# A change to a kernel

A Trainium2 kernel in raw Bass. Each change is traced through the code before it is run; then its result is given, and at the end why.

## The kernel

This version passes the check below. Parts that the changes do not touch are left out, as marked.

~~~python
from contextlib import ExitStack
import numpy as np
import concourse.bass as bass
from concourse import mybir
ALU = mybir.AluOpType
ACT = mybir.ActivationFunctionType
AX_X = mybir.AxisListType.X
F32 = mybir.dt.float32
F32R = mybir.dt.float32r
P = 128
MASKED = -1e30
class Shapes:
# ... lines 13 to 45 left out
def xattn_ffn_kernel(nc, x, ctx_1024, Wk, Wv, bv, Wq, bq, Wo, bo,
# ... lines 47 to 49 left out
    D = sh.d
    NT, KT, TAIL, NKEYS = sh.tiles, sh.ktiles, sh.tail, sh.keys
    DEPTH = wqkv.shape[0]
    INNER = wqkv.shape[2] // 3
    HD = q_scale.shape[1]
    H = INNER // HD
    HID = sh.hid
    WIN = HD
# ... lines 58 to 60 left out
    PAIRS = NT // 2
    HALVES = 2
    UNITS = PAIRS * HALVES
    HK = KT // HALVES
# ... lines 65 to 70 left out
    G = 2
    NG = (HK + G) // G
# ... lines 73 to 85 left out
    def merges_at(u):
        if u == UNITS - 1:
            return PAIRS - 1
        return u // HALVES - 1 if u and u % HALVES == 0 else None
# ... lines 90 to 95 left out
    for u in range(UNITS):
        for g in range(NG):
            if g in exp_late:
                exps.append((u, *exp_late[g]))
            if g in exp_steps and u + 1 < UNITS:
                exps.append((u + 1, *exp_steps[g]))
    exp_at = {e: i for i, e in enumerate(exps)}
    RING = 4
    N_UNITS = DEPTH * NT
    GT = 4
    NG_F = NT // GT
# ... lines 107 to 112 stand in the diff
        def sb(name, shape, dt=F32, stack=ctx):
            return stack.enter_context(nc.sbuf_tensor(name, shape, dt))
        psum = ctx.enter_context(nc.psum_tensor("psum", [P, 8, 512], F32))
        x_sb = sb("x_sb", [P, NT, D])
        y_sb = [sb(f"y{l}", [P, NT, D]) for l in range(DEPTH)]
        mat = sb("mat", [P, 3, P])
        ident, down, edge = mat[:, 0, :], mat[:, 1, :], mat[:, 2, :]
        stats = sb("stats", [P, NT, 6])
        mv = sb("mv", [P, NT, 2])
        rstd = sb("rstd", [P, NT, 1])
        minus_half = sb("minus_half", [P, 2 * H])
        first = ExitStack()
        with first:
            a = lambda name, shape, dt=F32: sb(name, shape, dt, first)
            keyT = a("keyT", [P, 2, NKEYS], F32R)
            qh = a("qh", [P, 2, NT * P], F32R)
            qT = a("qT", [P, NT * P])
            w4 = a("w4", [P, 4, D])
            S0 = a("S0", [P, 2, hkeys[-1]])
            EARLY = 4 * (2 * NKEYS + 3 * NT * P + 4 * D + 2 * hkeys[-1])
# ... lines 133 to 149 left out
            oh = a("oh", [P, HALVES, 2, D])
            mmin = a("mmin", [P, 2])
            al = a("al", [P, HALVES, 2])
# ... lines 153 to 159 left out
        def f(name, shape, dt=F32):
            taken_bytes[0] += 4 * int(np.prod(shape[1:]))
            return sb(name, shape, dt, second)
        wqkv_sb = f("wqkv_sb", [P, DEPTH, 3 * INNER])
        rotl = f("rotl", [P, DEPTH, NT, 2, 2, HD])
        sc_b = f("sc_b", [P, 2, DEPTH, HD])
        mask = f("mask", [P, 2, WIN + P])
        mask_r = f("mask_r", [P, 2, WIN + P], F32R)
# ... lines 168 to 174 stand in the diff
        ra = f("ra", [P, 2, 2, H, HD])
        rb = f("rb", [P, 2, H, HD])
        ss = f("ss", [P, 2 * H])
        rinv = f("rinv", [P, 2, 2 * H])
        r8 = f("r8", [P, 3, H])
        kn = f("kn", [P, H, HD])
        qTh = f("qTh", [P, 2, H // 2, P])
        v_sb = f("v_sb", [P, VS, INNER])
        assert taken_bytes[0] <= EARLY, (taken_bytes[0], EARLY)
        hT = [hT0, f("hT1", [P, WIN + NT * P + 4])]
        wo_sb = f("wo_sb", [P, DEPTH, INNER // P, D])
# ... lines 186 to 192 stand in the diff
        nb = f("nb", [P, 2, H])
        z = f("z", [P, 2, H])
        rz = f("rz", [P, H])
        prob = f("prob", [P, 2, H // 2, WIN + P])
        ptA = f("ptA", [P, 2, H // 2, P])
        ptB = f("ptB", [WIN, 2, H // 2, WIN])
        o_sb = f("o_sb", [P, H, HD])
        oT = f("oT", [P, INNER // P, P])
        y1 = [f(f"yatt{l}", [P, NT, D]) for l in range(DEPTH)]
# ... lines 202 to 209 left out
        gl = f("gl", [P, NBLK, GT * P])
        mid = f("mid", [P, NBLK, GT * P])
        assert taken_bytes[0] <= LATE
        ld_x, ld_w, ld_t, ld_m, ld_b = (sem(s) for s in ("ld_x", "ld_w", "ld_t", "ld_m", "ld_b"))
        LOADS = 5
        ld_c = [sem(f"ld_c{i}") for i in range(LOADS)]
        ld_s, ld_bq = sem("ld_s"), sem("ld_bq")
        stored = sem("stored")
        norm_parts = [slice(0, NT // 2), slice(NT // 2, NT), slice(0, NT - 2), slice(NT - 2, NT)]
        ld_qkv, ld_g, ld_k, ld_wo, ld_f = (sem(s) for s in ("ld_qkv", "ld_g", "ld_k", "ld_wo", "ld_f"))
        half_set = sem("half_set")
        dve_link, act_link, pool_link = sem("dve_link"), sem("act_link"), sem("pool_link")
        var_ready, rstd_ready, xn_ready = sem("var_ready"), sem("rstd_ready"), sem("xn_ready")
        pre_pe, pre_act = sem("pre_pe"), sem("pre_act")
        q_low, bvr_ready, bias_made = sem("q_low"), sem("bvr_ready"), sem("bias_made")
        x_turned, x_moved, q_made, q_high = sem("x_turned"), sem("x_moved"), sem("q_made"), sem("q_high")
        ct_ready, ct_high, ct_low = sem("ct_ready"), sem("ct_high"), sem("ct_low")
        vh_ready, vl_ready = sem("vh_ready"), sem("vl_ready")
        scores_ready, scores_moved = sem("scores_ready"), sem("scores_moved")
        max_ready, prob_ready = sem("max_ready"), sem("prob_ready")
        ring_ready, high_ready, ring_done = sem("ring_ready"), sem("high_ready"), sem("ring_done")
        pv_done, accb_ready, acc_read = sem("pv_done"), sem("accb_ready"), sem("acc_read")
        alpha_in, alpha_ready = sem("alpha_in"), sem("alpha_ready")
# ... lines 233 to 238 stand in the diff
        f_vp = [sem(f"f_vp{i}") for i in range(VS)]
        f_sq, f_ss, f_rinv, f_rab, f_rsum, f_kn, f_r8 = (
            sem(s) for s in ("f_sq", "f_ss", "f_rinv", "f_rab", "f_rsum", "f_kn", "f_r8"))
        f_qT, f_kT, f_qT_moved, f_kT_moved = (sem(s) for s in ("f_qT", "f_kT", "f_qT_moved", "f_kT_moved"))
        a_s, a_nb, a_p, a_t, a_tb, a_tA, a_tB, a_o, a_on, a_oT, a_oTm, a_wo, a_y1 = (
            sem(s) for s in ("a_s", "a_nb", "a_p", "a_t", "a_tb", "a_tA", "a_tB", "a_o", "a_on", "a_oT", "a_oTm",
                             "a_wo", "a_y1"))
        m_left = sem("m_left")
        m_sh, m_h2, m_var, m_rs, m_hn, m_hT, m_h2T, m_w1, m_gelu, m_mid, m_w2, m_y = (
            sem(s) for s in ("m_sh", "m_h2", "m_var", "m_rs", "m_hn", "m_hT", "m_h2T", "m_w1", "m_gelu",
# ... lines 249 to 254 left out
        FFN_LOADS = 2 + DEPTH * (3 * NBLK + 2)
        G_LOADS = 3 * DEPTH
        @block.sync
        def _(sp):
            sp.dma_start(x_sb[:, :, :], x_tok).then_inc(ld_x, 16)
            sp.dma_start(ident, mats[:, 0, :]).then_inc(ld_m, 16)
# ... lines 261 to 263 left out
            def load_weight(i, w):
                sp.dma_start(w4[:, i, :], w).then_inc(ld_w, 16)
# ... lines 266 to 269 left out
            sp.dma_start(bqc[:, :], bq.rearrange("(p a) -> p a", a=1)).then_inc(ld_bq, 16)
            load_weight(2, Wv)
            load_context(1)
            sp.dma_start(bvc[:, :], bv.rearrange("(p a) -> p a", a=1)).then_inc(ld_b, 16)
            sp.dma_start(bob[:, :], bo.rearrange("(a d) -> a d", a=1).broadcast_to([P, D])).then_inc(ld_b, 16)
            for i in range(2, LOADS):
                load_context(i)
            sp.dma_start(rawt[0:TAIL, :], ctx_1024[0, KT * P:NKEYS, :]).then_inc(ld_t, 16)
            sp.dma_start(mat[:, 1:3, :], mats[:, 1:3, :]).then_inc(ld_s, 16)
            sp.wait_ge(scores_ready, UNITS * 2 * CH)
            sp.dma_start(wqkv_sb[:, :, :], wqkv.rearrange("l p n -> p l n")).then_inc(ld_qkv, 16)
            for l in range(DEPTH):
                sp.dma_start(rotl[:, l, :, :, :, :],
                             rot_tab.rearrange("p t (c k d) -> p t c k d", c=2, k=2)).then_inc(ld_g, 16)
                for i, s in enumerate((q_scale, k_scale)):
                    sp.dma_start(sc_b[:, i, l, :], s[l:l + 1, :].broadcast_to([P, HD])).then_inc(ld_g, 16)
            sp.dma_start(mask[:, :, :], mask_tab).then_inc(ld_k, 16)
            sp.wait_ge(pv_done, UNITS * NG)
            sp.dma_start(wo_sb[:, :, :, :], wo.rearrange("l (c p) n -> p l c n", p=P)).then_inc(ld_wo, 16)
# ... lines 289 to 301 stand in the diff
                    sp.wait_ge(a_o, 2 * (n - VS + 2))
                sp.dma_start(v_prev[:, n % VS, :], v_sb[WIN:2 * WIN, n % VS, :]).then_inc(f_vp[n % VS], 16)
            for g in range(NT // GT):
                sp.wait_ge(x_out, g + 1)
                sp.dma_start(out_tok[:, g * GT:(g + 1) * GT, :], x_sb[:, g * GT:(g + 1) * GT, :]).then_inc(stored, 16)
            sp.wait_ge(stored, 16 * (NT // GT))
# ... lines 308 to 311 left out
        def cross_tensor(pe):
# ... lines 313 to 354 left out
            def scores(u, j, c):
# ... lines 356 to 360 left out
                rows = slice((2 * p + j) * P, (2 * p + j + 1) * P)
# ... lines 362 to 382 left out
            def weigh(u, g):
# ... lines 384 to 397 left out
                m.then_inc(pv_done, 1)
# ... lines 399 to 411 left out
            for u in range(UNITS):
                for g in range(NG):
                    turn(u, g)
                    if u and g == 3:
                        output(u - 1)
# ... lines 417 to 432 stand in the diff
                weigh(u, NG - 2)
                weigh(u, NG - 1)
        def last_output(pe):
            pe.wait_ge(acc_read, UNITS)
# ... lines 437 to 439 left out
        def place(n):
            return divmod(n, NT)
        def is_unit(n):
            return 0 <= n < N_UNITS
        def group_from(n, lag):
            m = n - lag
            return m // GT - 1 if m > 0 and m % GT == 0 and m // GT - 1 < DEPTH * NG_F else None
# ... lines 447 to 458 stand in the diff
                front.append(("shift", group_from(n, 0)))
        fat = {e: i for i, e in enumerate(front)}
        taken = {"yT": f_hT, "q": f_q_moved, "k": f_k_moved, "v": f_v_moved, "qT": f_qT_moved, "kT": f_kT_moved,
                 "w2": m_y, "hn": m_h2T, "shift": m_h2}
        def front_bank(kind, n):
            return fat[kind, n] % 2
        def enter_front(pe, kind, n):
            i = fat[kind, n]
            if i >= 2:
                before, m = front[i - 2]
                pe.wait_ge(taken[before], m + 1)
            return psum[:, i % 2, :]
# ... lines 471 to 477 stand in the diff
            pe.transpose(b[:, 0:P], y_sb[l][:, t, :], ident).then_inc(f_yT, 1)
        def project(pe, n):
            l, t = place(n)
            if n == 0:
                pe.wait_ge(ld_qkv, 16)
            pe.wait_ge(f_hT, n + 1)
            h = hT[l][:, WIN + t * P:WIN + (t + 1) * P]
            for i, (kind, made) in enumerate((("q", f_q), ("k", f_k), ("v", f_v))):
                b = enter_front(pe, kind, n)
                pe.matmul(b[:, 0:INNER], h, wqkv_sb[:, l, i * INNER:(i + 1) * INNER], start=True, stop=True)\
                  .then_inc(made, 1)
        def turn_qk(pe, n):
            pe.wait_ge(f_rsum, n + 1)
            b = enter_front(pe, "qT", n)
            for a_ in range(H // 2):
                m = pe.transpose(b[:, a_ * P:(a_ + 1) * P],
                                 ra[:, n % 2, 0, 2 * a_:2 * a_ + 2, :].rearrange("p h d -> p (h d)"), ident)
# ... lines 495 to 503 left out
        def att_scores(pe, n, hg):
# ... lines 505 to 514 left out
            for b in range(2):
                rows = slice(b * HD, (b + 1) * HD)
# ... lines 517 to 535 left out
        def att_weigh(pe, n, hg):
# ... lines 537 to 545 left out
            elif hg == 0:
                pe.wait_ge(accb_ready, UNITS)
            for e in range(H // 2):
# ... lines 549 to 551 left out
                if t:
                    m = pe.matmul(psum[0:WIN, 7, hd * HD:(hd + 1) * HD], ptB[:, hg, e, :],
                                  v_prev[:, (n - 1) % VS, hd * HD:(hd + 1) * HD], start=False, stop=True,
                                  skip_group_check=True)
# ... lines 556 to 576 left out
        def shift(pe, k):
            l, g = divmod(k, NG_F)
            if k == 0:
                pe.wait_ge(ld_f, 16 * FFN_LOADS)
# ... lines 581 to 596 left out
        def hidden(pe, k):
            l = k // NG_F
            pe.wait_ge(m_h2T, k + 1)
            done = min((k + 1) * GT + 2, N_UNITS)
            pe.wait_ge(a_on, done)
            pe.wait_ge(a_y1, min(done, (k + 1) * GT + 1))
            for i, (kind, b) in enumerate(wborder):
                if i >= 2:
                    pe.wait_ge(m_gelu if kind else m_mid, k * NBLK + b)
                c0, w = blk[b]
                pe.matmul(psum[0:w, 6 + i % 2, :], wbsb[:, l, kind * HID + c0:kind * HID + c0 + w],
                          h2T[:, :], start=True, stop=True).then_inc(m_w1, 1)
        def feed_out(pe, k):
            l = k // NG_F
            pe.wait_ge(m_mid, (k + 1) * NBLK)
            bank = enter_front(pe, "w2", k)
# ... lines 613 to 648 stand in the diff
                    out_proj(pe, n - 1)
                if is_unit(n):
                    att_weigh(pe, n, 0)
                    att_weigh(pe, n, 1)
                if group_from(n, 0) is not None:
                    shift(pe, group_from(n, 0))
        @block.scalar
        def _(act):
# ... lines 657 to 666 left out
            def values_high(i):
                if i < LOADS:
                    act.wait_ge(ld_c[i], 16)
                    ts = slice(i * piece, (i + 1) * piece)
                    act.copy(vals[:, 0, ts, :], raw[:, ts, :]).then_inc(vh_ready, 1)
# ... lines 672 to 693 left out
            def high(u, g):
                act.wait_ge(ring_ready, at["T", u, g] + 1)
                k = u * NG + g
                if k >= RING:
                    act.wait_ge(pv_done, k - RING + 1)
                tiles = group(u % HALVES, g)
                rows = tiles[0][1]
# ... lines 701 to 717 left out
            def acc_b(u):
                act.wait_ge(pv_done, (u + 1) * NG)
# ... lines 720 to 722 left out
            def alphas(p):
                act.wait_ge(alpha_in, p + 1)
                act.activation(al[:, :, :], al[:, :, :], ACT.Exp).then_inc(alpha_ready, 1)
            def key_move(n):
                act.wait_ge(f_k, n + 1)
                if n:
                    act.wait_ge(f_rab, n)
                act.copy(qk[:, 1, :, :], psum[:, front_bank("k", n), :].rearrange("p (h d) -> p h d", h=H))\
                   .then_inc(f_k_moved, 1)
            def squares(n):
# ... lines 733 to 736 left out
                act.activation(sq[:, :, :], qk[:, :, :, :].rearrange("p k h d -> p (k h) d"), ACT.Square).then_inc(f_sq, 1)
            def qk_turned(n):
# ... lines 739 to 745 left out
                if n >= NT:
                    act.wait_ge(a_s, 2 * min(n - NT + 2, NT))
# ... lines 748 to 783 left out
            def hn_turned(k):
                l = k // NG_F
                act.wait_ge(m_hT, k + 1)
                if k:
                    act.wait_ge(m_w1, 2 * NBLK * k)
                act.activation(h2T[:, :], psum[:, front_bank("hn", k), :], ACT.Identity, bias=lnc[:, 1, l:l + 1],
                               scale=lnc[:, 0, l:l + 1]).then_inc(m_h2T, 1)
            def gates(k):
                l = k // NG_F
                if k:
                    act.wait_ge(m_mid, k * NBLK)
                for b, (c0, w) in enumerate(blk):
                    act.wait_ge(m_w1, 2 * NBLK * k + 2 * b + 1)
# ... lines 797 to 800 left out
            for u in range(UNITS):
                for g in range(NG):
                    high(u, g)
                    if g in exp_late:
# ... lines 805 to 832 stand in the diff
                    turned_a(n, 0)
                if is_unit(n + 1):
# ... lines 835 to 840 stand in the diff
                    squares(n + 2)
                if group_from(n, 0) is not None:
                    shifted(group_from(n, 0))
        @block.gpsimd
        def _(pool):
# ... lines 846 to 850 left out
            powers(0, norm_parts[0])
            powers(1, norm_parts[1])
            for i in range(LOADS):
                ts = slice(i * piece, (i + 1) * piece)
                pool.wait_ge(vh_ready, i + 1)
                pool.tensor_tensor(vals[:, 1, ts, :], raw[:, ts, :], vals[:, 0, ts, :].bitcast(F32), ALU.subtract)\
# ... lines 857 to 865 left out
            hh = HD // 2
            for l in range(DEPTH):
                for k in range(2):
                    r = rotl[:, l, :, 0, k, :]
                    m = pool.tensor_tensor(r, r, sc_b[:, k, l, :].unsqueeze(1).broadcast_to([P, NT, HD]), ALU.mult)
                    for e in range(2):
                        r = rotl[:, l, :, 1, k, e * hh:(e + 1) * hh]
                        m = pool.tensor_tensor(r, r, sc_b[:, k, l, (1 - e) * hh:(2 - e) * hh].unsqueeze(1)
                                               .broadcast_to([P, NT, hh]), ALU.mult)
                m.then_inc(rot_ready, 1)
            def rotate(n):
                pool.wait_ge(f_rab, n + 1)
                pool.tensor_tensor(ra[:, n % 2, :, :, :], ra[:, n % 2, :, :, :], rb[:, :, :, :], ALU.add).then_inc(f_rsum, 1)
                pool.wait_ge(f_ss, n + 1)
                if n >= 2:
                    pool.wait_ge(f_kn, n - 1)
                pool.tensor_tensor(rinv[:, n % 2, :], ss[:, :], minus_half[:, :], ALU.pow).then_inc(f_rinv, 1)
            def left_half(k):
# ... lines 884 to 887 left out
                pool.tensor_copy(h2[:, :, 0:HD], y1[l][:, g * GT:(g + 1) * GT, 0:HD]).then_inc(m_left, 1)
                pool.wait_ge(m_var, k + 1)
                pool.tensor_tensor(frs[:, :], fve[:, :], minus_half[:, 0:GT], ALU.pow).then_inc(m_rs, 1)
            for n in range(-2, LAST_STEP):
# ... lines 892 to 897 stand in the diff
        @block.vector
        def _(dve):
            links = [0]
            def link(ins):
# ... lines 902 to 920 stand in the diff
            def context_low(i):
                c0, w = 512 * i, min(512, NKEYS - 512 * i)
                dve.wait_ge(ct_high, i + 1)
                dve.tensor_tensor(keyT[:, 1, c0:c0 + w], psum[:, 4 + i % 4, 0:w], keyT[:, 0, c0:c0 + w].bitcast(F32),
                                  ALU.subtract).then_inc(ct_low, 1)
            def query_low(b):
                cols = slice(b * 512, (b + 1) * 512)
                dve.wait_ge(q_high, b + 1)
                dve.scalar_tensor_tensor(qh[:, 1, cols], psum[:, b, :], bqk, qh[:, 0, cols].bitcast(F32),
                                         ALU.add, ALU.subtract).then_inc(q_low, 1)
            dve.wait_ge(ld_x, 16)
            norm_stats(0)
            norm_stats(1)
            dve.wait_ge(ld_b, 32)
            dve.tensor_copy(bvr[:, :], bvc[:, 0:1].broadcast_to([P, P])).then_inc(bvr_ready, 1)
            normalise(0).then_inc(xn_ready, 1)
            context_low(0)
            normalise(1).then_inc(xn_ready, 1)
            dve.wait_ge(pre_act, 2)
            dve.tensor_tensor(bob[:, :], psum[:, 1, D:2 * D], bob[:, :], ALU.add).then_inc(bias_made, 1)
# ... lines 941 to 947 left out
            def move_scores(u, j, c):
# ... lines 949 to 955 left out
                if u >= HALVES:
                    dve.wait_ge(ring_done, at["T", u - HALVES, NG - 1] + 1)
# ... lines 958 to 969 left out
                if c == CH - 1:
                    link(dve.tensor_reduce(nmax[:, u, j:j + 1], cmax[:, u, j, :], AX_X, ALU.max))
                    dve.tensor_scalar(nmax[:, u, j:j + 1], nmax[:, u, j:j + 1], -1.0, None, ALU.mult).then_inc(max_ready, 1)
# ... lines 973 to 987 left out
            def acc_a(u):
# ... lines 989 to 992 left out
                dve.tensor_tensor(uT[:, :], psum[:, 6, 256:512], uT[:, :], ALU.add).then_inc(acc_read, 1)
            def move_output(u):
# ... lines 995 to 1002 left out
                dve.wait_ge(moved, at["O", u, 0] + 1 if u < UNITS - 1 else 1)
            def merge_in(p):
# ... lines 1005 to 1007 left out
                link(dve.tensor_tensor(mmin[:, :], nmax[:, u0, :], nmax[:, u1, :], ALU.min))
                for h, u in ((0, u0), (1, u1)):
                    m = dve.tensor_tensor(al[:, h, :], mmin[:, :], nmax[:, u, :], ALU.subtract)
                m.then_inc(alpha_in, 1)
            def merge_weights(p):
                u0, u1 = HALVES * p, HALVES * p + 1
                dve.wait_ge(alpha_ready, p + 1)
                for h, u in ((0, u0), (1, u1)):
                    dve.wait_ge(prob_ready, exp_at[u, 1, CH - 1] + 1)
                    m = dve.tensor_reduce(zs[:, h, :], zpart[:, u, :, :], AX_X, ALU.add)
                link(m)
                link(dve.tensor_tensor(zs[:, :, :], zs[:, :, :], al[:, :, :], ALU.mult))
                link(dve.tensor_tensor(zt[:, :], zs[:, 0, :], zs[:, 1, :], ALU.add))
                link(dve.reciprocal(zt[:, :], zt[:, :]))
# ... lines 1022 to 1034 stand in the diff
            def h_turn(n):
                l, t = place(n)
                dve.wait_ge(f_yT, n + 1)
                c = WIN + t * P
                dve.tensor_copy(hT[l][0:HD, c:c + P], psum[0:HD, front_bank("yT", n), 0:P])
                dve.tensor_copy(hT[l][HD:D, c + 1:c + 1 + P], psum[HD:D, front_bank("yT", n), 0:P]).then_inc(f_hT, 1)
            def query_move(n):
                dve.wait_ge(f_q, n + 1)
                if n:
                    dve.wait_ge(f_sq, n)
                dve.tensor_copy(qk[:, 0, :, :], psum[:, front_bank("q", n), :].rearrange("p (h d) -> p h d", h=H))\
                   .then_inc(f_q_moved, 1)
            def value_move(n):
                dve.wait_ge(f_v, n + 1)
                if n >= VS:
# ... lines 1050 to 1056 stand in the diff
                dve.wait_ge(f_q_moved, n + 1)
                dve.wait_ge(f_k_moved, n + 1)
                if n:
# ... lines 1060 to 1084 stand in the diff
                dve.tensor_tensor(kn[:, :, :], ra[:, n % 2, 1, :, :],
                                  rinv[:, n % 2, H:2 * H].unsqueeze(2).broadcast_to([P, H, HD]), ALU.mult).then_inc(f_kn, 1)
            def maxima(n, hg):
                i = 2 * n + hg
                dve.wait_ge(a_s, i + 1)
                q = H // 2
                if i >= 4:
                    dve.wait_ge(a_p, i - 3)
                link(dve.tensor_reduce(mx[:, hg * q:(hg + 1) * q].rearrange("p (e b) -> p b e", b=2),
                                       psum[:, 2 + 2 * hg:4 + 2 * hg, 0:2 * (WIN + P)].rearrange("p a (h k) -> p a h k", h=2),
                                       AX_X, ALU.max))
                dve.wait_ge(f_r8, n + 1)
                dve.scalar_tensor_tensor(nb[:, n % 2, hg * q:(hg + 1) * q], mx[:, hg * q:(hg + 1) * q], -1.0,
                                         r8[:, n % 3, hg * q:(hg + 1) * q], ALU.mult, ALU.mult).then_inc(a_nb, 1)
                dve.wait_ge(a_nb, i + 1)
            def turned_b(n, hg):
                l, t = place(n)
                if t:
                    dve.wait_ge(a_tb, moved_b(2 * n + hg))
                    if n >= 2:
                        dve.wait_ge(a_o, 2 * (n - 1) + hg + 1)
                    dve.tensor_copy(ptB[:, hg, :, :], psum[0:WIN, 3 + 2 * hg, 0:H // 2 * WIN].rearrange("p (a t) -> p a t", t=WIN))\
                       .then_inc(a_tB, 1)
            def o_norm(n):
# ... lines 1109 to 1113 left out
                dve.tensor_tensor(o_sb[:, :, :], psum[:, 7, :].rearrange("p (h d) -> p h d", h=H),
                                  rz[:, :].unsqueeze(2).broadcast_to([P, H, HD]), ALU.mult).then_inc(a_on, 1)
                dve.wait_ge(a_on, n + 1)
            def add_att(n):
                l, t = place(n)
                dve.wait_ge(a_wo, n + 1)
                dve.tensor_tensor(y1[l][:, t, :], psum[:, 6, 0:D], y_sb[l][:, t, :], ALU.add).then_inc(a_y1, 1)
            def group_stats(k):
# ... lines 1122 to 1127 left out
                link(m)
                for s in range(GT):
                    m = dve.bn_aggr(fmv[:, s, :], fstats[:, s, :])
                link(m)
                dve.tensor_scalar(fve[:, :], fmv[:, :, 1], EPS, None, ALU.add).then_inc(m_var, 1)
            def group_norm(k):
# ... lines 1134 to 1136 left out
                for s in range(GT):
                    m = dve.tensor_scalar(hn[:, s, :], h2[:, s, :], fmv[:, s, 0:1], frs[:, s:s + 1],
                                          ALU.subtract, ALU.mult)
                m.then_inc(m_hn, 1)
                dve.wait_ge(m_hn, k + 1)
            def gated(k):
# ... lines 1143 to 1148 stand in the diff
                    dve.scalar_tensor_tensor(mid[0:w, b, :], psum[0:w, 7, :],
                                             b1c[0:w, l, 0, b:b + 1], gl[0:w, b, :], ALU.add, ALU.mult).then_inc(m_mid, 1)
            def add_feed(k):
                l, g = divmod(k, NG_F)
                ts = slice(g * GT, (g + 1) * GT)
                fed = psum[:, front_bank("w2", k), :].rearrange("p (s d) -> p s d", d=D)
                dve.wait_ge(m_w2, k + 1)
                if l + 1 < DEPTH:
                    dve.tensor_tensor(y_sb[l + 1][:, ts, :], fed, y1[l][:, ts, :], ALU.add).then_inc(m_y, 1)
                else:
                    dve.tensor_tensor(last[:, :, :], fed, y1[l][:, ts, :], ALU.add).then_inc(m_y, 1)
                    dve.wait_ge(m_y, k + 1)
                    dve.tensor_tensor(x_sb[:, ts, :], x_sb[:, ts, :], last[:, :, :], ALU.add).then_inc(x_out, 1)
                    dve.wait_ge(x_out, g + 1)
# ... lines 1163 to 1166 left out
            for u in range(UNITS):
                for g in range(NG):
                    low(u, g)
                    if u == 0 and g == 9:
                        link(dve.tensor_tensor(x_sb[:, :, :], x_sb[:, :, :],
# ... lines 1172 to 1235 stand in the diff
                if is_unit(n + 2):
                    square_sums(n + 2)
                if is_unit(n):
# ... lines 1239 to 1245 stand in the diff
                    normalise(3).then_inc(y0_ready, 1)
                if group_from(n, 0) is not None:
                    group_stats(group_from(n, 0))
_INS = ['x', 'ctx_1024', 'L0_xattn_Wk', 'L0_xattn_Wv', 'L0_xattn_bv', 'L0_xattn_Wq', 'L0_xattn_bq', 'L0_xattn_Wo',
        'L0_xattn_bo', 'L0_ffn_wqkv', 'L0_ffn_q_scale', 'L0_ffn_k_scale', 'L0_ffn_wo', 'L0_ffn_ln_g', 'L0_ffn_ln_b',
        'L0_ffn_w1', 'L0_ffn_b1', 'L0_ffn_w2', 'L0_ffn_b2']
_OUTS = [((1, 1024, 128), 'float32')]
def kernel(**inputs):
# ... lines 1254 to 1262 left out
    for name, a in given.items():
        arrays[f"in_{name}_dram"] = a
        args.append(nc.dram_tensor(f"in_{name}_dram", a.shape, _mybir.dt.from_np(a.dtype), kind="ExternalInput").ap())
    for i, (shape, dtype) in enumerate(_OUTS):
        dt = _mybir.dt.from_np(_np.dtype(dtype))
        args.append(nc.dram_tensor(f"out_{i}_dram", shape, dt, kind="ExternalOutput").ap())
# ... lines 1269 to 1272 left out
~~~

## The check

Each version is built for the chip and then run in the instruction-level simulator with its race detector on. The run must end, and the outputs must be finite and agree with the reference within bounds. A version can fail by a data race, a semaphore race, a deadlock, NaN or inf, wrong values, a read of memory that it has not written, or a refusal by the build. The simulator fills memory that was never written with NaN and refuses most reads of bytes that still belong to an earlier tile.

## Change 1, to the kernel above

~~~diff
--- before.py
+++ after.py
@@ -107,6 +107,9 @@
     NBLK = (HID + P - 1) // P
     VS = 4
     blk = [(b * P, min(P, HID - b * P)) for b in range(NBLK)]
+    HID_PAD = blk[-1][1] // 32 * 32
+    B2_ROW = -(-blk[-1][1] // 32) * 32
+    assert B2_ROW < P
     with ExitStack() as ctx:
         def sem(name):
             return ctx.enter_context(nc.semaphore(name))
@@ -168,7 +171,6 @@
         ident_r = f("ident_r", [P, P], F32R)
         assert taken_bytes[0] <= 4 * 2 * NKEYS
         kTh = f("kTh", [P, H // 2, WIN + NT * P])
-        ones_row = f("ones_row", [1, P])
         hT0 = f("hT0", [P, WIN + NT * P + 4])
         qk = f("qk", [P, 2, H, HD])
         sq = f("sq", [P, 2 * H, HD])
@@ -186,7 +188,6 @@
         wbsb = f("wbsb", [P, DEPTH, 2 * HID])
         w2_sb = f("w2_sb", [P, DEPTH, NBLK, D])
         b1c = f("b1c", [P, DEPTH, 2, NBLK])
-        b2r = f("b2r", [1, DEPTH, D])
         lnc = f("lnc", [P, 2, DEPTH])
         v_prev = f("v_prev", [WIN, VS, INNER])
         mx = f("mx", [P, H])
@@ -233,6 +234,7 @@
         last_made, last_read = sem("last_made"), sem("last_read")
         y0_ready = sem("y0_ready")
         x_out = sem("x_out")
+        pads_set = sem("pads_set")
         rot_ready, ends_set, const_ready = sem("rot_ready"), sem("ends_set"), sem("const_ready")
         f_yT, f_hT, f_q, f_k, f_v, f_q_moved, f_k_moved, f_v_moved = (
             sem(s) for s in ("f_yT", "f_hT", "f_q", "f_k", "f_v", "f_q_moved", "f_k_moved", "f_v_moved"))
@@ -289,13 +291,15 @@
             sp.dma_start(wbsb[:, :, :], w1.rearrange("l p n -> p l n")).then_inc(ld_f, 16)
             for l in range(DEPTH):
                 for b, (c0, w) in enumerate(blk):
+                    if b == NBLK - 1:
+                        sp.wait_ge(pads_set, 2)
                     sp.dma_start(w2_sb[0:w, l, b, :], w2[l, c0:c0 + w, :]).then_inc(ld_f, 16)
                     for k in range(2):
                         sp.dma_start(b1c[0:w, l, k, b:b + 1],
                                      b1[l, k * HID + c0:k * HID + c0 + w].rearrange("(p a) -> p a", a=1)).then_inc(ld_f, 16)
                 sp.dma_start(lnc[:, 0, l:l + 1], ln_g[l, :].rearrange("(p a) -> p a", a=1)).then_inc(ld_f, 16)
                 sp.dma_start(lnc[:, 1, l:l + 1], ln_b[l, :].rearrange("(p a) -> p a", a=1)).then_inc(ld_f, 16)
-            sp.dma_start(b2r[:, :, :], b2.rearrange("(a l) d -> a l d", a=1)).then_inc(ld_f, 16)
+            sp.dma_start(w2_sb[B2_ROW:B2_ROW + 1, :, NBLK - 1, :], b2.rearrange("(a l) d -> a l d", a=1)).then_inc(ld_f, 16)
             for n in range(N_UNITS):
                 sp.wait_ge(f_v_moved, n + 1)
                 if n >= VS:
@@ -417,16 +421,16 @@
                     if g in SC_STEP and u + 1 < UNITS:
                         scores(u + 1, *divmod(SC_STEP[g], CH))
                     if u == UNITS - 1:
-                        if g == 3:
+                        if g == 1:
                             pe.wait_ge(scores_moved, UNITS * 2 * CH)
                             turn_y(pe, 0)
-                        if g == 4:
+                        if g == 3:
                             project(pe, 0)
-                        if g == 7:
+                        if g == 6:
                             turn_y(pe, 1)
                         if g == 8:
                             project(pe, 1)
-                        if g == 10:
+                        if g == 11:
                             turn_qk(pe, 0)
                     if g >= 2:
                         weigh(u, g - 2)
@@ -447,12 +451,17 @@
         LAST_STEP = N_UNITS + 3
         front = []
         for n in range(-2, LAST_STEP):
-            if group_from(n, 2) is not None:
+            feed = group_from(n, 2) is not None
+            if feed:
                 front.append(("w2", group_from(n, 2)))
             if is_unit(n + 2):
-                front += [(kind, n + 2) for kind in ("yT", "q", "k", "v")]
+                front.append(("yT", n + 2))
+            if is_unit(n + 2) and not feed:
+                front += [(kind, n + 2) for kind in ("q", "k", "v")]
             if is_unit(n + 1):
                 front += [(kind, n + 1) for kind in ("qT", "kT")]
+            if is_unit(n + 2) and feed:
+                front += [(kind, n + 2) for kind in ("q", "k", "v")]
             if group_from(n, 1) is not None:
                 front.append(("hn", group_from(n, 1)))
             if group_from(n, 0) is not None:
@@ -471,7 +480,7 @@
         def turn_y(pe, n):
             l, t = place(n)
             if l == 0:
-                pe.wait_ge(y0_ready, 1 if t < NT - 2 else 2)
+                pe.wait_ge(y0_ready, t // 2 + 1)
             else:
                 pe.wait_ge(m_y, (l - 1) * NG_F + t // GT + 1)
             b = enter_front(pe, "yT", n)
@@ -613,36 +622,40 @@
             for s in range(GT):
                 o = bank[:, s * D:(s + 1) * D]
                 for b, (c0, w) in enumerate(blk):
-                    pe.matmul(o, mid[0:w, b, s * P:(s + 1) * P], w2_sb[0:w, l, b, :], start=(b == 0), stop=False,
-                              skip_group_check=True)
-                m = pe.matmul(o, ones_row[:, :], b2r[:, l, :], start=False, stop=True, skip_group_check=True)
+                    rows = w if b < NBLK - 1 else B2_ROW + 1
+                    m = pe.matmul(o, mid[0:rows, b, s * P:(s + 1) * P], w2_sb[0:rows, l, b, :], start=(b == 0),
+                                  stop=(b == NBLK - 1), skip_group_check=True)
             m.then_inc(m_w2, 1)
         @block.tensor
         def _(pe):
             cross_tensor(pe)
             for n in range(0, LAST_STEP):
-                if group_from(n, 2) is not None:
-                    hidden(pe, group_from(n, 2))
+                feed = group_from(n, 2) is not None
                 if is_unit(n):
                     att_scores(pe, n, 0)
-                if group_from(n, 2) is not None:
-                    feed_out(pe, group_from(n, 2))
-                if is_unit(n + 2):
+                if is_unit(n + 2) and not feed:
                     turn_y(pe, n + 2)
                 if is_unit(n):
                     att_scores(pe, n, 1)
+                if feed:
+                    hidden(pe, group_from(n, 2))
+                    feed_out(pe, group_from(n, 2))
                 if n == 0:
                     last_output(pe)
                 if is_unit(n - 1):
                     turn_o(pe, n - 1)
-                if is_unit(n + 2):
+                if is_unit(n + 2) and not feed:
                     project(pe, n + 2)
                 if is_unit(n):
                     att_turn(pe, n, 0)
+                if is_unit(n + 2) and feed:
+                    turn_y(pe, n + 2)
                 if is_unit(n + 1):
                     turn_qk(pe, n + 1)
                 if is_unit(n):
                     att_turn(pe, n, 1)
+                if is_unit(n + 2) and feed:
+                    project(pe, n + 2)
                 if group_from(n, 1) is not None:
                     turn_hn(pe, group_from(n, 1))
                 if is_unit(n - 1):
@@ -805,28 +818,29 @@
                         expo(u, *exp_late[g])
                     if g in exp_steps and u + 1 < UNITS:
                         expo(u + 1, *exp_steps[g])
-                    if g == 7 and merges_at(u) is not None:
+                    if g == 4 and merges_at(u) is not None:
                         alphas(merges_at(u))
                     if u == UNITS - 1:
+                        if g == 3:
+                            key_move(0)
                         if g == 4:
-                            key_move(0)
-                        if g == 5:
                             squares(0)
                         if g == 8:
                             key_move(1)
                         if g == 9:
                             squares(1)
-                        if g == 11:
+                        if g == 12:
                             qk_turned(0)
                 acc_b(u)
             for n in range(0, LAST_STEP):
-                if group_from(n, 2) is not None:
+                feed = group_from(n, 2) is not None
+                if feed:
                     gates(group_from(n, 2))
                 if is_unit(n):
                     probs(n, 0)
                 if is_unit(n - 1):
                     o_turned(n - 1)
-                if is_unit(n + 2):
+                if is_unit(n + 2) and not feed:
                     key_move(n + 2)
                 if is_unit(n):
                     probs(n, 1)
@@ -835,6 +849,8 @@
                     qk_turned(n + 1)
                 if is_unit(n):
                     turned_a(n, 1)
+                if is_unit(n + 2) and feed:
+                    key_move(n + 2)
                 if group_from(n, 1) is not None:
                     hn_turned(group_from(n, 1))
                 if is_unit(n + 2):
@@ -892,6 +908,11 @@
                 if is_unit(n + 2):
                     rotate(n + 2)
                 if n == 0:
+                    pool.wait_ge(pv_done, UNITS * NG)
+                    pool.memset(w2_sb[HID_PAD:P, :, NBLK - 1, :], 0.0).then_inc(pads_set, 1)
+                    pool.memset(mid[HID_PAD:P, NBLK - 1, :], 0.0).then_inc(pads_set, 1)
+                    pool.wait_ge(pads_set, 2)
+                    pool.memset(mid[B2_ROW:B2_ROW + 1, NBLK - 1, :], 1.0).then_inc(pads_set, 1)
                     powers(3, norm_parts[3])
                 if group_from(n, 0) is not None:
                     left_half(group_from(n, 0))
@@ -902,19 +923,22 @@
                 links[0] += 1
                 ins.then_inc(dve_link, 1)
                 dve.wait_ge(dve_link, links[0])
-            def norm_stats(i):
-                ts = range(NT)[norm_parts[i]]
+            def channel_sums(ts):
                 for t in ts:
                     m = dve.bn_stats(stats[:, t, :], x_sb[:, t, :])
-                link(m)
+                return m
+            def norm_stats(i, sums=True):
+                ts = range(NT)[norm_parts[i]]
+                if sums:
+                    link(channel_sums(ts))
                 for t in ts:
                     m = dve.bn_aggr(mv[:, t, :], stats[:, t, :])
                 link(m)
                 dve.tensor_scalar(rstd[:, norm_parts[i], :], mv[:, norm_parts[i], 1:2], EPS, None, ALU.add)\
                    .then_inc(var_ready, 1)
-            def normalise(i):
+            def normalise(i, ts=None):
                 dve.wait_ge(rstd_ready, i + 1)
-                for t in range(NT)[norm_parts[i]]:
+                for t in range(NT)[norm_parts[i]] if ts is None else ts:
                     m = dve.tensor_scalar(y_sb[0][:, t, :], x_sb[:, t, :], mv[:, t, 0:1], rstd[:, t, 0:1],
                                           ALU.subtract, ALU.mult)
                 return m
@@ -1022,13 +1046,9 @@
                 for j in range(2):
                     m = dve.tensor_scalar(al[:, :, j], al[:, :, j], zt[:, j:j + 1], None, ALU.mult)
                 link(m)
-            def merge(p):
+            def merge(p, h):
                 for j in range(2):
-                    m = dve.scalar_tensor_tensor(x_sb[:, 2 * p + j, :], oh[:, 0, j, :], al[:, 0, j:j + 1],
-                                                 x_sb[:, 2 * p + j, :], ALU.mult, ALU.add)
-                link(m)
-                for j in range(2):
-                    m = dve.scalar_tensor_tensor(x_sb[:, 2 * p + j, :], oh[:, 1, j, :], al[:, 1, j:j + 1],
+                    m = dve.scalar_tensor_tensor(x_sb[:, 2 * p + j, :], oh[:, h, j, :], al[:, h, j:j + 1],
                                                  x_sb[:, 2 * p + j, :], ALU.mult, ALU.add)
                 link(m)
             hh = HD // 2
@@ -1050,7 +1070,7 @@
                     dve.wait_ge(a_o, 2 * (n - VS + 1))
                     dve.wait_ge(f_vp[n % VS], 16 * (n // VS))
                 dve.tensor_copy(v_sb[:, n % VS, :], psum[:, front_bank("v", n), :]).then_inc(f_v_moved, 1)
-            def rotate(n):
+            def rotate(n, k):
                 l, t = place(n)
                 if t == 0:
                     dve.wait_ge(rot_ready, l + 1)
@@ -1060,25 +1080,27 @@
                     dve.wait_ge(f_rsum, n)
                 if n >= 2:
                     dve.wait_ge(f_qT, n - 1)
-                for k in range(2):
-                    dve.tensor_tensor(ra[:, n % 2, k, :, :], qk[:, k, :, :],
-                                      rotl[:, l, t, 0, k, :].unsqueeze(1).broadcast_to([P, H, HD]), ALU.mult)
-                    for e in range(2):
-                        m = dve.tensor_tensor(rb[:, k, :, e * hh:(e + 1) * hh], qk[:, k, :, (1 - e) * hh:(2 - e) * hh],
-                                              rotl[:, l, t, 1, k, e * hh:(e + 1) * hh].unsqueeze(1).broadcast_to([P, H, hh]),
-                                              ALU.mult)
-                m.then_inc(f_rab, 1)
+                dve.tensor_tensor(ra[:, n % 2, k, :, :], qk[:, k, :, :],
+                                  rotl[:, l, t, 0, k, :].unsqueeze(1).broadcast_to([P, H, HD]), ALU.mult)
+                for e in range(2):
+                    m = dve.tensor_tensor(rb[:, k, :, e * hh:(e + 1) * hh], qk[:, k, :, (1 - e) * hh:(2 - e) * hh],
+                                          rotl[:, l, t, 1, k, e * hh:(e + 1) * hh].unsqueeze(1).broadcast_to([P, H, hh]),
+                                          ALU.mult)
+                if k == 1:
+                    m.then_inc(f_rab, 1)
             def square_sums(n):
                 dve.wait_ge(f_sq, n + 1)
                 if n:
                     dve.wait_ge(f_rinv, n)
                 link(dve.tensor_reduce(ss[:, :], sq[:, :, :], AX_X, ALU.add))
                 dve.tensor_scalar(ss[:, :], ss[:, :], 1e-24, None, ALU.max).then_inc(f_ss, 1)
-            def key_norm(n):
+            def query_factor(n):
                 dve.wait_ge(f_rinv, n + 1)
                 if n >= 3:
                     dve.wait_ge(a_p, 2 * (n - 2))
                 dve.tensor_scalar(r8[:, n % 3, :], rinv[:, n % 2, 0:H], QK_SCALE, None, ALU.mult).then_inc(f_r8, 1)
+            def key_norm(n):
+                dve.wait_ge(f_rinv, n + 1)
                 dve.wait_ge(f_rsum, n + 1)
                 if n:
                     dve.wait_ge(f_kT, n)
@@ -1143,6 +1165,8 @@
                 l = k // NG_F
                 if k:
                     dve.wait_ge(m_w2, k)
+                else:
+                    dve.wait_ge(pads_set, 3)
                 for b, (c0, w) in enumerate(blk):
                     dve.wait_ge(m_gelu, k * NBLK + b + 1)
                     dve.wait_ge(m_w1, 2 * NBLK * k + 2 * b + 2)
@@ -1172,64 +1196,87 @@
                                                bob[:, :].unsqueeze(1).broadcast_to([P, NT, D]), ALU.add))
                     if u and g == 3:
                         move_output(u - 1)
-                    if merges_at(u) is not None:
-                        if g == 6:
+                        if merges_at(u) is not None:
                             merge_in(merges_at(u))
-                        if g == 8:
+                    if merges_at(u) is not None and u < UNITS - 1:
+                        if g == 5:
                             merge_weights(merges_at(u))
-                            if u < UNITS - 1:
-                                merge(merges_at(u))
+                        if g in (6, 7):
+                            merge(merges_at(u), g - 6)
                     if g in SC_STEP and u + 1 < UNITS:
                         move_scores(u + 1, *divmod(SC_STEP[g], CH))
-                    if u == UNITS - 2 and g == 10:
-                        norm_stats(2)
+                    if u == UNITS - 2:
+                        if 8 <= g < 8 + PAIRS - 1:
+                            link(channel_sums((2 * (g - 8), 2 * (g - 8) + 1)))
+                        if g == 8 + PAIRS - 1:
+                            norm_stats(2, sums=False)
                     if u == UNITS - 1:
+                        if g < PAIRS - 1:
+                            normalise(2, (2 * g, 2 * g + 1)).then_inc(y0_ready, 1)
                         if g == 0:
-                            normalise(2).then_inc(y0_ready, 1)
-                            link(dve.memset(ones_row[:, :], 1.0))
-                            link(dve.memset(hT[0][:, 0:WIN + 1], 0.0))
+                            dve.memset(hT[0][:, 0:WIN + 1], 0.0)
+                        if g == 1:
                             dve.memset(kTh[:, :, 0:WIN], 0.0).then_inc(ends_set, 1)
+                        if g == 2:
+                            h_turn(0)
                         if g == 3:
-                            h_turn(0)
+                            query_move(0)
                         if g == 4:
-                            query_move(0)
                             value_move(0)
                         if g == 5:
-                            rotate(0)
-                            square_sums(0)
+                            rotate(0, 0)
+                        if g == 6:
+                            rotate(0, 1)
                         if g == 7:
                             h_turn(1)
+                            square_sums(0)
                         if g == 8:
                             query_move(1)
+                            merge_weights(PAIRS - 1)
+                        if g == 9:
                             value_move(1)
-                        if g == 9:
+                        if g == 10:
+                            query_factor(0)
                             key_norm(0)
-                            rotate(1)
+                        if g == 11:
+                            rotate(1, 0)
+                        if g == 12:
+                            rotate(1, 1)
                             square_sums(1)
                 acc_a(u)
             for n in range(0, LAST_STEP):
-                if group_from(n, 2) is not None:
-                    gated(group_from(n, 2))
+                feed = group_from(n, 2) is not None
                 if is_unit(n):
                     maxima(n, 0)
-                if group_from(n, 2) is not None:
-                    add_feed(group_from(n, 2))
-                if is_unit(n + 2):
+                if is_unit(n + 2) and not feed:
                     h_turn(n + 2)
                 if is_unit(n):
                     maxima(n, 1)
+                if feed:
+                    gated(group_from(n, 2))
+                    add_feed(group_from(n, 2))
+                if is_unit(n + 2) and not feed:
+                    query_move(n + 2)
                 if is_unit(n + 1):
+                    query_factor(n + 1)
                     key_norm(n + 1)
-                if is_unit(n + 2):
-                    query_move(n + 2)
+                if is_unit(n + 2) and not feed:
                     value_move(n + 2)
+                if is_unit(n + 2) and feed:
+                    h_turn(n + 2)
                 if is_unit(n):
                     turned_b(n, 0)
                 if group_from(n, 1) is not None:
                     group_norm(group_from(n, 1))
+                if is_unit(n + 2) and feed:
+                    query_move(n + 2)
+                    value_move(n + 2)
+                if is_unit(n) and feed:
+                    turned_b(n, 1)
                 if is_unit(n + 2):
-                    rotate(n + 2)
-                if is_unit(n):
+                    rotate(n + 2, 0)
+                    rotate(n + 2, 1)
+                if is_unit(n) and not feed:
                     turned_b(n, 1)
                 if is_unit(n - 1):
                     add_att(n - 1)
@@ -1239,7 +1286,8 @@
                     o_norm(n)
                 if n == 0:
                     move_output(UNITS - 1)
-                    merge(PAIRS - 1)
+                    merge(PAIRS - 1, 0)
+                    merge(PAIRS - 1, 1)
                     norm_stats(3)
                     dve.memset(hT[1][:, 0:WIN + 1], 0.0)
                 if n == 1:
~~~

### Trace

1. Hunks in order.
   - New `HID_PAD`, `B2_ROW`.
   - `ones_row` and `b2r` removed, so later `f` tiles move down.
   - New semaphore `pads_set`.
   - SP waits on `pads_set` before each last-block `w2_sb` load, and `b2` goes to row `B2_ROW` of `w2_sb`.
   - The last unit's tensor steps move to g 1, 3, 6, 8, 11.
   - `front` is reordered for feed steps. `y0_ready` is counted in pairs. `feed_out` uses `rows`.
   - PE, ACT and DVE loops are reordered. `alphas` moves to g 4.
   - Pool gets three memsets.
   - `norm_stats`, `normalise`, `merge`, `rotate` and `key_norm` are split.
   - `gated` waits `pads_set` 3.
   - The hT[0] and kTh memsets are placed at g 0 and g 1, and the hT link is dropped.

2. Bias row. `mid[0:rows, b, ...]` and `w2_sb[0:rows, l, b, :]` with `rows = B2_ROW + 1`. HID is in left-out lines. For a last block of 85 rows, HID_PAD = 64 and B2_ROW = 96, so 97 rows are read. Rows 0..84 hold data, 85..95 are zero in both operands, and row 96 holds 1.0 and b2. The product gives the old sum plus b2, once per layer and s. Memsets start at partitions 64 and 96. A last block of 128 would trip `assert B2_ROW < P`, but the printed lines do not give that size.

3. Is every one of those bytes written before the read? Pool zeroes `w2_sb[64:128]` and `mid[64:128]`, waits `pads_set` 2, then writes row 96 of mid. SP waits 2 before the overlapping w2 load and so before the b2 load. PE reads w2 after `ld_f` at 16*FFN_LOADS; the count is still wbsb + b2 + per-layer loads. Mid data rows 64..84 are written by DVE after `dve.wait_ge(pads_set, 3)`, and PE waits `m_mid`. The third increment comes only after Pool's own wait for 2, so 2 can be met only by the first two memsets. This closes by `pool.wait_ge(pads_set, 2)`.

4. Can SP starve someone while waiting? Pool reaches the memsets at n = 0 after `rotate(2)`, which needs DVE `rotate(2, 1)`, which needs `project(2)` and moves. None of these needs a load behind the SP wait: wqkv, tables, mask, wo and w1 are issued earlier. The first v_prev store is needed only for unit 1 at n = 1. No cycle.

5. Does the early mid memset land on live cross-attention bytes? It waits `pv_done` UNITS*NG, and `f_rab` 3 came after PE's `project(2)`, itself after `last_output`. The line setting LATE and the place of `oh` relative to it are left out; the assert `taken_bytes[0] <= LATE` still guards, and tiles only moved down.

6. Does g == 12 exist? NG is not printed. The passing code uses g == 11, so NG >= 12. HK = KT/2, and LOADS = 5 pieces suggest KT is a multiple of 10; KT = 40 gives NG = 11, too few, and KT = 50 gives HK = 25, NG = 27 // 2 = 13. So g runs to 12 and `rotate(1, 1)`, `square_sums(1)` and `qk_turned(0)` run. This rests on an inferred KT.

7. Last unit order. front starts yT0 q0 k0 v0 yT1 q1 k1 v1 qT0 kT0.
   - PE g 1: `turn_y(0)` needs `y0_ready` 1, given at DVE g 0.
   - PE g 3: k0 needs `f_hT` 1 (DVE g 2), and v0 needs `f_q_moved` 1 (DVE g 3, after `low(u, 3)` and `move_output`). PE has already issued turn 3 and `output`, so DVE can get there.
   - PE g 6: yT1 needs `f_k_moved` 1 (ACT g 3).
   - PE g 8: q1 needs `f_v_moved` 1 (DVE g 4), and v1 needs `query_move(1)` at DVE g 8.
   - PE g 11: `turn_qk(0)` needs k1 moved (ACT g 8), v1 moved (DVE g 9) and `f_kn` 1 (DVE g 10).
   - ACT g 12 follows. No cycle.

8. Merges. `merge_in` is now nested in `if u and g == 3`, after `move_output`; ACT `alphas` at g 4, `merge_weights` at g 5 (g 8 in the last unit), `merge` halves at g 6 and 7, each linked. oh is next rewritten at g 3 of the next unit. At UNITS-2 the sums run at g 8, 9, 10 over tiles 0..5 (NT = 8), after pair 2 merged at g 7, and `norm_stats(2, sums=False)` is at g 11. Each sum is linked.

9. `y0_ready`: three increments at g 0..2 and a fourth from `normalise(3)`. Tiles 6 and 7 wait 4, tiles 2 and 3 wait 2. All match.

10. Feed step n = 6. front: w2_0, yT8, qT7, kT7, q8, k8, v8. PE: both `att_scores`, `hidden`, `feed_out`, `turn_o`, `att_turn(6,0)`, `turn_y(8)`, `turn_qk(7)`, `att_turn(6,1)`, `project(8)`. Same order, so banks agree.
    - DVE does both `maxima` before `gated`; their scores precede `hidden`. ACT's `gates` waits only on `hidden`.
    - yT8 needs `m_y` 1 from `add_feed`. kT7 needs `h_turn(8)`, which follows `key_norm(7)`. v8 needs `query_move(8)`, behind `turned_b(6,0)`, whose transposes PE has already issued.
    - ACT `key_move(8)` follows `turned_a(6,1)`, also earlier on PE. No cycle.
    - Bank 6 and 7 waits: `a_on` 6 and `a_y1` 5, both from step 5.
    - At n = 18 only the feed remains.

11. Ordinary step. `query_move(n+2)` now precedes `key_norm(n+1)`; PE's `project(n+2)` precedes `turn_qk(n+1)`. kT waits `f_v_moved` and `f_kn`, both produced without kT itself. The qk overwrite follows `square_sums(n+1)`, whose link comes after both `rotate` halves. Closed by that `link`.

12. The dropped link: `dve.memset(hT[0][:, 0:WIN + 1], 0.0)` at g 0, then `h_turn(0)` at g 2 writes column WIN on rows 0:HD, which overlaps. `f_yT` 1 depends on `y0_ready` 1, issued before the memset, so it does not cover it. Lines of `low` between are left out. Both writes are on Vector; the Trainium skill's Vector page says a held-back pipe flush is no visibility fence for a read after a write, and reports stale reads; for two writes it reports nothing. Several Vector instructions separate the two (`low`, a kTh memset, `normalise`), and that engine's queue is strict FIFO. PE reads column WIN only after `f_hT` 1. The value is right; whether the detector objects is not settled by a printed line.

13. Weighing. Deadlock, bias arithmetic and pad coverage all close. The riskiest new access is the 97-row read of mid and w2, closed by `pads_set` 3 in `gated` and 2 on SP. The residual doubts are the unlinked hT memset, which would be a data race if it fails, and the left-out NG and LATE. The forecast is a pass with moderate confidence.

Verdict before the run: it passes the check (chance of passing: 64 in 100).

### Result

The version failed with a data race.

~~~text
RaceCondition: Single-core race (core 0)
WRITE(hT0) without proper synchronization with prior op WRITE(hT0) which is DVE instruction #321, but this WRITE is only synchronized with DVE instructions through #320.
Prior Instruction I-5625 : DVE Memset out=[dt.float32@hT0_set:[[1092, 128], [1, 65]]] mode=Const constant=0 
Current Instruction I-5638 : DVE TensorCopy wait:S[f_yT]>=1 out=[dt.float32@hT0_set+64:[[1092, 64], [1, 128]]] in=[dt.float32@psum_set:[[4096, 64], [1, 128]]] 
~~~

## Trying a fix

Step 12 found this: Memset #321 and I-5638 both write column 64 on 64 rows; `f_yT` covers Vector only through #320. The hT[0] memset lost its `link`; a completion wait there restores order. The `hT[1]` memset is unchanged, so stays.

~~~diff
--- before.py
+++ after.py
@@ -1215,5 +1215,5 @@
                             normalise(2, (2 * g, 2 * g + 1)).then_inc(y0_ready, 1)
                         if g == 0:
-                            dve.memset(hT[0][:, 0:WIN + 1], 0.0)
+                            link(dve.memset(hT[0][:, 0:WIN + 1], 0.0))
                         if g == 1:
                             dve.memset(kTh[:, :, 0:WIN], 0.0).then_inc(ends_set, 1)
~~~

The `link` makes Vector wait for the memset's own increment before g 1, so `h_turn(0)` follows its completion. `links` counts the extra increment, and the wait needs no other engine, so it adds no cycle. No space changes. Left is what the early stop may have hidden: `NG` must reach g 12, and the feed steps and the bias row have yet to be checked. A pass is likely. Chance of passing: 84 in 100.

The patched version failed with a data race.

~~~text
RaceCondition: Serialization hazard (Pool instruction with Q7 core 4 writing SBUF partitions 64-79 then Pool instruction with Q7 core 0 writing SBUF partitions 64-79): the earlier instruction is Pool instruction #35 and engine Pool is only synchronized with Pool instructions through #33 when the current instruction issues; two Q7 cores both reading, or both writing, the same 16 SBUF partitions at the same time can corrupt data and hang the Pool engine (seen on trn2 hardware). Make the Pool engine wait for the earlier instruction's completion before it issues the current one.
Earlier instruction:
I-4814 :  PL TensorTensor wait:S[f_kn]>=1 out=[dt.float32@rinv_set:[[32, 128], [1, 16]]] in=[dt.float32@ss_set:[[16, 128], [1, 16]], dt.float32@minus_half_set:[[16, 128], [1, 16]]] op=AluOpType.pow  update:S[f_rinv]++1
Current instruction:
[cut]
~~~

### A second try, on top of the first

The first fault is gone; another that it hid shows. Pool instruction #35 is the `ALU.pow` of `rotate(2)` over all 128 partitions: core 4 writes 64-79. A memset starting at `HID_PAD`, 64, puts core 0 there. The current instruction is cut; core and partitions fit the new `w2_sb` memset, the next issued. Its `pv_done` wait covers no completion of the pow. Waiting for `f_rinv` 3, the pow's own increment for unit 2, does. The two `HID_PAD` memsets share one mapping, and `pads_set` 2 precedes the third. The same slip follows: the `B2_ROW` memset starts at a shifted partition, and `powers(3)`, likely over all partitions, follows with no wait for it. A wait for `pads_set` 3 closes that.

~~~diff
--- before.py
+++ after.py
@@ -910,8 +910,10 @@
                 if n == 0:
                     pool.wait_ge(pv_done, UNITS * NG)
+                    pool.wait_ge(f_rinv, 3)
                     pool.memset(w2_sb[HID_PAD:P, :, NBLK - 1, :], 0.0).then_inc(pads_set, 1)
                     pool.memset(mid[HID_PAD:P, NBLK - 1, :], 0.0).then_inc(pads_set, 1)
                     pool.wait_ge(pads_set, 2)
                     pool.memset(mid[B2_ROW:B2_ROW + 1, NBLK - 1, :], 1.0).then_inc(pads_set, 1)
+                    pool.wait_ge(pads_set, 3)
                     powers(3, norm_parts[3])
                 if group_from(n, 0) is not None:
~~~

By n = 0 Pool has issued `rotate` for units 0, 1 and 2, so `f_rinv` reaches exactly 3 when the pow completes. Both new waits count Pool's own earlier increments, so neither adds a cycle or space. The changes of core mapping before the first memset and after the third are then both fenced. The feed steps and the bias row remain unchecked behind this stop, but the trace's order for them holds, so a pass is likely. Chance of passing: 85 in 100.

The patched version passed the check.

The run confirms that the fences around Pool's memsets and the restored `link` together suffice for this check; the patched version was not run on a chip. The patch cures both reported faults. It gives up the overlap of these memsets with Pool's neighbouring work, and of Vector's hT[0] memset with its next instruction. The `pads_set` 3 wait, which rests on a likely reading of `powers`, whose lines are left out, was not tested alone. A Vector wait on `ends_set` after the `kTh` memset might also serve.

## Why change 1 failed

The first message gives the rule: issue order on Vector does not order two overlapping writes there; an observed completion must cover the first. The `link` on the memset protected the pair before the change.

For a chip that pair is unclear. The Trainium skill's Vector page measures stale reads, removed by one intervening operation; here the pair is two writes, and several operations intervene.

The second rule concerns Pool. The Q7 cores are counted from the operand's start partition, so a memset that starts at `HID_PAD` gives the same partitions to other cores than an instruction from partition 0. Pool must wait for the earlier one's completion. This hazard is real on trn2. The kernel before the change had none of these three memsets.

The trace in hindsight. Step 12 found the exact pair and rightly said that `f_yT` 1 "does not cover it". It then let "strict FIFO" stand for completion and declared the value right, leaving the detector's view open. The removed line carried a `link` around this very memset, and no printed Vector line between the two writes waits for the memset. The left-out `low` lines could have held one; the message shows that they did not.

Step 13 listed the pair as a residual doubt and still forecast a pass.

The second fault was missed. Step 2 noted that the memsets "start at partitions 64 and 96", and step 3 followed their bytes and `pads_set`, but neither asked which Q7 core serves those partitions or what Pool had issued just before. Step 13's "pad coverage" therefore closed the bytes and not the cores. The orders in steps 8, 9 and 10 hold, and the passing run of the patched version bears out the g 12 of step 6.

To carry over. When a change drops a completion wait on a Vector write, find the next overlapping access and follow its semaphore chain back. If the chain ends at an instruction issued before that write, and no other wait or explicit drain between the two covers the write, this checker reports a race, even on one engine with other instructions between. For a new Pool instruction that starts at another partition, check that Pool's waits or an explicit drain cover, directly or through another engine, the completion of every earlier Pool instruction that gives the same partitions to another core, both reading or both writing them; check the Pool instructions after it in the same way.
